# A change to a kernel

A Trainium2 kernel in Tile for eight cores. Each change is traced through the code before it is run; then its result is given, and at the end why.

## The kernel

This version passes the check below.

~~~python
import concourse.tile as tile
import concourse.bass as bass
from concourse import mybir
BF = mybir.dt.bfloat16
F32 = mybir.dt.float32
ALU = mybir.AluOpType
ACT = mybir.ActivationFunctionType
ET = mybir.EngineType
NB = 4
S = 512
D = 256
EPS = 1e-5
def input_shard_spec():
    m = ("core_a", "core_b", "hbm")
    return {"L0_attn_x": (m, None, None), "L0_c": (m, None)}
def kernel(tc, ins, outs):
    nc = tc.nc
    K = Kern(tc, ins, outs)
    K.run()
def bc(ap, shape, axis):
    return ap.unsqueeze(axis).to_broadcast(shape)
class Kern:
    def __init__(self, tc, ins, outs):
        self.tc, self.nc, self.ins, self.out = tc, tc.nc, ins, outs[0]
    def run(self):
        tc = self.tc
        with tc.sbuf_pool(name="w", bufs=1) as self.w, \
                tc.sbuf_pool(name="s", bufs=2) as self.s, \
                tc.tile_pool(name="dr", bufs=2, space=bass.MemoryType.DRAM) as self.dr, \
                tc.psum_pool(name="pg", bufs=2) as self.pg, \
                tc.psum_pool(name="psc", bufs=2) as self.psc, \
                tc.psum_pool(name="py", bufs=1) as self.py:
            with tc.block(schedule_with_timeline_sim=True):
                self.body()
    def gen(self, shape, dt=F32):
        return self.pg.tile(shape, dt, name="gen", tag="gen")
    def st(self, name, shape, dt=BF, bufs=None):
        return self.s.tile(shape, dt, name=name, tag=name, bufs=bufs) if bufs else self.s.tile(shape, dt, name=name, tag=name)
    def wt(self, name, shape, dt=BF):
        return self.w.tile(shape, dt, name=name, tag=name)
    def setup_loads(self):
        nc, I = self.nc, self.ins
        ld = nc.sync.dma_start
        lg = nc.gpsimd.dma_start
        la = nc.scalar.dma_start
        self.xt = [self.wt(f"x{b}", [128, 4, D]) for b in range(NB)]
        x = I["L0_attn_x"]
        def ldx(eng, b):
            eng(out=self.xt[b][:], in_=x[b, :, :].rearrange("(t p) d -> p t d", p=128))
        ldx(ld, 0)
        self.c_nat = self.wt("c_nat", [4, D])
        la(out=self.c_nat[:], in_=I["L0_c"][:, :])
        self.wmod = self.s.tile([128, 2, 6 * D], BF, name="wmod", tag="every", bufs=1)
        la(out=self.wmod[:], in_=I["L0_wmod"][:, :].rearrange("(k p) n -> p k n", p=128))
        self.NV = 98
        self.vst = self.wt("vst", [128, self.NV])
        self.voff = {}
        off = 0
        def vec(name, key, n):
            nonlocal off
            self.voff[name] = (off, n)
            sl = self.vst[:, off:off + n]
            v = I[key]
            if len(v.shape) == 1:
                src = v[:].rearrange("(k p) -> p k", p=128)
            else:
                src = v[:, :].rearrange("(k p) m -> p k m", p=128)
                sl = sl.rearrange("p (k m) -> p k m", m=v.shape[1])
            with nc.allow_non_contiguous_dma(reason="vectors"):
                lg(out=sl, in_=src)
            off += n
        vec("ln1w", "L0_attn_ln1_w", 2)
        vec("ln1b", "L0_attn_ln1_b", 2)
        self.convb_w = self.s.tile([128, 512, 4], BF, name="convbw", tag="gT", bufs=1)
        ld(out=self.convb_w[:].rearrange("p d j -> p (d j)"),
           in_=I["L0_attn_conv_w"][:, :].flatten().partition_broadcast(128))
        self.inw = self.wt("inw", [128, 2, 1024])
        ld(out=self.inw[:], in_=I["L0_attn_in_proj_w"][:, :].rearrange("(k p) n -> p k n", p=128))
        vec("convb", "L0_attn_conv_b", 4)
        vec("dtb", "L0_attn_dt_b", 4)
        vec("Alog", "L0_attn_A_log", 64)
        vec("Dp", "L0_attn_D_param", 4)
        self.xpw = self.wt("xpw", [128, 4, 48])
        ld(out=self.xpw[:], in_=I["L0_attn_x_proj_w"][:, :].rearrange("(k p) n -> p k n", p=128))
        self.dtw = self.wt("dtw", [16, 512])
        ld(out=self.dtw[:], in_=I["L0_attn_dt_w"][:, :])
        def wload(name, key, kt, n, eng):
            t = self.wt(name, [128, kt, n])
            eng(out=t[:], in_=I[key][:, :].rearrange("(k p) n -> p k n", p=128))
            return t
        self.qw = wload("qw", "L0_attn_q_w", 2, D, ld)
        self.kw = wload("kw", "L0_attn_k_w", 2, D, ld)
        self.vw = wload("vw", "L0_attn_v_w", 2, D, ld)
        vec("qb", "L0_attn_q_b", 2)
        vec("kb", "L0_attn_k_b", 2)
        vec("vb", "L0_attn_v_b", 2)
        vec("ln2w", "L0_attn_ln2_w", 2)
        vec("ln2b", "L0_attn_ln2_b", 2)
        vec("b1", "L0_attn_ffn_b1", 8)
        assert off == self.NV, off
        for b in range(1, NB):
            ldx(ld, b)
        self.ow = wload("ow", "L0_attn_o_w", 2, D, ld)
        self.sow = wload("sow", "L0_attn_ssm_out_w", 4, D, ld)
        self.mixb = self.wt("mixb", [128, D])
        ld(out=self.mixb[:], in_=I["L0_attn_mix_weight"][:].partition_broadcast(128))
        self.rows = self.wt("rows", [128, 3, D])
        ld(out=self.rows[:, 0, :], in_=I["L0_attn_o_b"][:].partition_broadcast(128))
        ld(out=self.rows[:, 1, :], in_=I["L0_attn_ffn_b2"][:].partition_broadcast(128))
        ld(out=self.rows[:, 2, :], in_=I["L0_ffn_base_b"][:].partition_broadcast(128))
        self.w1 = wload("w1", "L0_attn_ffn_w1", 2, 1024, ld)
        self.w2 = wload("w2", "L0_attn_ffn_w2", 8, D, ld)
        self.bw_nat = wload("bwn", "L0_ffn_base_w", 2, D, ld)
        self.rw_nat = self.wt("rwn", [8, D])
        ld(out=self.rw_nat[:], in_=I["L0_ffn_router_w"][:, :])
        self.rbb = self.wt("rbb", [128, 8])
        ld(out=self.rbb[:], in_=I["L0_ffn_router_b"][:].partition_broadcast(128))
        self.moew = self.wt("moew", [128, 2, 384])
        with nc.allow_non_contiguous_dma(reason="lora"):
            for k in range(2):
                ld(out=self.moew[:, k, 256:384].rearrange("p (e r) -> p e r", r=16),
                   in_=I["L0_ffn_lora_A"][:, k * 128:(k + 1) * 128, :].rearrange("e p r -> p e r"))
        self.lbw = self.wt("lbw", [128, D])
        ld(out=self.lbw[:], in_=I["L0_ffn_lora_B"][:, :, :].rearrange("e r o -> (e r) o"))
    def v(self, name, i=0):
        o, n = self.voff[name]
        return self.vf[:, o + i:o + i + 1]
    def setup_early(self):
        nc = self.nc
        self.ident = self.wt("ident", [128, 128])
        nc.gpsimd.memset(self.ident[:], 1.0)
        nc.gpsimd.affine_select(self.ident[:], self.ident[:], pattern=[[1, 128]], compare_op=ALU.is_equal,
                                fill=0.0, base=0, channel_multiplier=-1)
        self.mhalf = self.wt("mhalf", [128, 4], F32)
        nc.gpsimd.memset(self.mhalf[:], -0.5)
        self.setup_loads()
        cs = self.wt("cs", [4, D])
        nc.scalar.activation(cs[:], self.c_nat[:], ACT.Silu)
        ps = self.gen([128, 2, 4], BF)
        for k in range(2):
            nc.tensor.transpose(ps[:, k, :], cs[:, k * 128:(k + 1) * 128], self.ident[0:4, 0:4])
        self.scT = self.wt("scT", [128, 2, 4])
        nc.vector.tensor_copy(self.scT[:], ps[:])
        self.scB = self.s.tile([128, 2, 4, 128], BF, name="scB", tag="x3", bufs=1)
        nc.vector.tensor_copy(self.scB[:], bc(self.scT[:], [128, 2, 4, 128], 3))
        self.mod = {k: self.wt("mod_" + k, [128, NB, D]) for k in ("sa", "ca", "ga", "gb")}
        for b in range(NB):
            self.mod_bc(b, 0, [("sa", 0), ("ca", 1)])
    def mod_bc(self, b, col, names):
        nc = self.nc
        ps = self.gen([128, 512])
        for i, (nm, j) in enumerate(names):
            for k in range(2):
                nc.tensor.matmul(ps[:, i * D:(i + 1) * D], self.scB[:, k, b, :], self.wmod[:, k, j * D:(j + 1) * D],
                                 start=(k == 0), stop=(k == 1))
        for i, (nm, j) in enumerate(names):
            src = ps[:, i * D:(i + 1) * D]
            if nm == "ca":
                nc.vector.tensor_scalar(self.mod[nm][:, b, :], src, 1.0, None, op0=ALU.add)
            else:
                nc.vector.tensor_copy(self.mod[nm][:, b, :], src)
    def setup_vec(self):
        nc = self.nc
        self.vf = self.wt("vf", [128, self.NV], F32)
        nc.vector.tensor_copy(self.vf[:], self.vst[:])
        self.cw = self.wt("cw", [128, 4, 2, 512])
        for j in range(4):
            wj = bc(self.convb_w[:, :, j], [128, 2, 512], 1)
            nc.vector.tensor_tensor(self.cw[:, j], self.inw[:, :, 0:512], wj, op=ALU.mult)
        self.A = self.wt("A", [128, 4, 16], F32)
        o, n = self.voff["Alog"]
        nc.scalar.activation(self.A[:].rearrange("p a b -> p (a b)"), self.vf[:, o:o + n], ACT.Exp)
        nc.vector.tensor_scalar(self.A[:], self.A[:], -1.0, None, op0=ALU.mult)
        mk = self.wt("mk", [128, 2], F32)
        pi = self.wt("pi", [128, 1], F32)
        idx = self.wt("idx", [128, 1], mybir.dt.int32)
        nc.gpsimd.iota(idx[:], pattern=[[0, 1]], base=0, channel_multiplier=1)
        i2 = self.wt("i2", [128, 3], mybir.dt.int32)
        nc.vector.tensor_scalar(i2[:, 0:1], idx[:], 16, None, op0=ALU.bitwise_and)
        nc.vector.tensor_scalar(i2[:, 1:2], idx[:], 31, None, op0=ALU.bitwise_and)
        i2f = self.wt("i2f", [128, 3], F32)
        nc.vector.tensor_copy(i2f[:, 0:2], i2[:, 0:2])
        nc.vector.tensor_scalar(mk[:, 1:2], i2f[:, 0:1], 1.0 / 16, None, op0=ALU.mult)
        nc.vector.tensor_scalar(mk[:, 0:1], i2f[:, 0:1], -1.0 / 16, 1.0, op0=ALU.mult, op1=ALU.add)
        self.mk = mk
        aug = self.wt("aug", [128, 2], F32)
        nc.vector.tensor_scalar(aug[:, 0:1], i2f[:, 1:2], 16.0, None, op0=ALU.is_equal)
        nc.vector.tensor_scalar(aug[:, 1:2], i2f[:, 1:2], 0.0, None, op0=ALU.is_equal)
        self.qbm = self.wt("qbm", [128, 2, 2], F32)
        self.kbm = self.wt("kbm", [128, 2, 2], F32)
        for j in range(2):
            for p in range(2):
                nc.vector.tensor_scalar(self.qbm[:, j, p:p + 1], self.v("qb", j), mk[:, p:p + 1], None, op0=ALU.mult)
                nc.vector.tensor_scalar(self.kbm[:, j, p:p + 1], self.v("kb", j), mk[:, p:p + 1], aug[:, p:p + 1],
                                        op0=ALU.mult, op1=ALU.add)
        self.Dd = self.wt("Dd", [128, 4, 128])
        for i in range(4):
            nc.gpsimd.tensor_scalar(self.Dd[:, i, :], self.ident[:], self.v("Dp", i), 0.0, op0=ALU.mult, op1=ALU.add)
    def setup_late(self):
        nc = self.nc
        e = self.s.tile([128, D], F32, name="al_e", tag="x1", bufs=1)
        al = self.s.tile([128, D], F32, name="al", tag="an", bufs=1)
        nc.scalar.activation(e[:], self.mixb[:], ACT.Exp, scale=-1.0)
        nc.vector.tensor_scalar(al[:], e[:], 1.0, None, op0=ALU.add)
        nc.vector.reciprocal(al[:], al[:])
        alb = self.wt("alb", [128, D])
        nc.vector.tensor_copy(alb[:], al[:])
        nc.vector.tensor_scalar(e[:], al[:], -1.0, 1.0, op0=ALU.mult, op1=ALU.add)
        omb = self.wt("omb", [128, D])
        nc.vector.tensor_copy(omb[:], e[:])
        self.owa = self.wt("owa", [128, 2, D])
        nc.gpsimd.tensor_tensor(self.owa[:], self.ow[:], bc(alb[:], [128, 2, D], 1), op=ALU.mult)
        self.sowa = self.wt("sowa", [128, 4, D])
        nc.gpsimd.tensor_tensor(self.sowa[:], self.sow[:], bc(omb[:], [128, 4, D], 1), op=ALU.mult)
        yield
        vbB = self.wt("vbB", [128, 2, 128])
        vo, _ = self.voff["vb"]
        nc.vector.tensor_copy(vbB[:], bc(self.vst[:, vo:vo + 2], [128, 2, 128], 2))
        ps = self.gen([128, D])
        for k in range(2):
            nc.tensor.matmul(ps[:], vbB[:, k, :], self.owa[:, k, :], start=(k == 0), stop=(k == 1))
        ob = self.s.tile([128, D], F32, name="ob", tag="an", bufs=1)
        nc.vector.tensor_tensor(ob[:], self.rows[:, 0, :], alb[:], op=ALU.mult)
        self.obias = self.wt("obias", [128, D])
        nc.vector.tensor_tensor(self.obias[:], ps[:], ob[:], op=ALU.add)
        yield
        for k in range(2):
            ps = self.gen([128, 264], BF)
            for o in range(2):
                nc.tensor.transpose(ps[:, o * 128:(o + 1) * 128], self.bw_nat[:, o, k * 128:(k + 1) * 128], self.ident[:])
            nc.vector.tensor_copy(self.moew[:, k, 0:256], ps[:, 0:256])
        self.rwT = self.wt("rwT", [128, 2, 8])
        ps = self.gen([128, 2, 8], BF)
        for k in range(2):
            nc.tensor.transpose(ps[:, k, :], self.rw_nat[:, k * 128:(k + 1) * 128], self.ident[0:8, 0:8])
        nc.vector.tensor_copy(self.rwT[:], ps[:])
        yield
        for b in range(NB):
            self.mod_bc(b, 0, [("ga", 2), ("gb", 5)])
            yield
        for nm in ("ga", "gb"):
            t = self.mod[nm]
            sg = self.s.tile([128, NB, D], BF, name="sg", tag="sg", bufs=1)
            nc.vector.tensor_scalar(sg[:], t[:], 0.0, 2.0, op0=ALU.is_ge, op1=ALU.mult)
            nc.vector.tensor_scalar(sg[:], sg[:], -1.0, None, op0=ALU.add)
            nc.vector.tensor_tensor(t[:], t[:], sg[:], op=ALU.mult)
            nc.vector.tensor_scalar(t[:], t[:], 0.25, None, op0=ALU.max)
            nc.vector.tensor_tensor(t[:], t[:], sg[:], op=ALU.mult)
            yield
        self.cbT = self.wt("cbT", [128, 2, NB], F32)
        self.sbT = self.wt("sbT", [128, 2, NB], F32)
        for dst, j, add in ((self.sbT, 3, 0.0), (self.cbT, 4, 1.0)):
            ps = self.gen([128, 2, NB])
            for m in range(2):
                for k in range(2):
                    nc.tensor.matmul(ps[:, m, :], self.wmod[:, k, j * D + m * 128:j * D + (m + 1) * 128],
                                     self.scT[:, k, :], start=(k == 0), stop=(k == 1))
            nc.vector.tensor_scalar(dst[:], ps[:], add, None, op0=ALU.add)
        yield
    def stats(self, srcs):
        nc = self.nc
        n = len(srcs)
        bs = self.st("bs", [128, 4, 6], F32)
        mv = self.st("mv", [128, 4, 2], F32)
        for i, a in enumerate(srcs):
            nc.vector.bn_stats(bs[:, i, :], a)
        for i in range(n):
            nc.vector.bn_aggr(mv[:, i, :], bs[:, i, :])
        ve = self.st("ve", [128, 4], F32)
        nc.vector.tensor_scalar(ve[:, 0:n], mv[:, 0:n, 1], EPS, None, op0=ALU.add)
        rs = self.st("rs", [128, 4], F32)
        nc.gpsimd.tensor_tensor(rs[:, 0:n], ve[:, 0:n], self.mhalf[:, 0:n], op=ALU.pow)
        return mv, rs
    def normalise(self, dst, src, mv, rs, i):
        self.nc.vector.tensor_scalar(dst, src, mv[:, i, 0:1], rs[:, i:i + 1], op0=ALU.subtract, op1=ALU.mult)
    def to_channels(self, xn, scale, bias, name, pad=0):
        nc = self.nc
        o = self.st(name, [128, 2, pad + S], bufs=1)
        if pad:
            nc.gpsimd.memset(o[:, :, 0:pad], 0.0)
        ps = self.gen([128, 2, S], BF)
        for c in range(2):
            for t in range(4):
                nc.tensor.transpose(ps[:, c, t * 128:(t + 1) * 128], xn[:, t, c * 128:(c + 1) * 128], self.ident[:])
        for c in range(2):
            nc.scalar.activation(o[:, c, pad:], ps[:, c, :], ACT.Identity, scale=scale[c], bias=bias[c])
        return o
    def phase_a(self, b):
        nc = self.nc
        xt = self.xt[b]
        mv, rs = self.stats([xt[:, t, :] for t in range(4)])
        xh = self.st("xh", [128, 4, D])
        for t in range(4):
            self.normalise(xh[:, t, :], xt[:, t, :], mv, rs, t)
        yield
        h = self.st("h", [128, 4, D], bufs=2)
        self.h[b] = h
        nc.vector.tensor_tensor(xh[:], xh[:], bc(self.mod["ca"][:, b, :], [128, 4, D], 1), op=ALU.mult)
        nc.vector.tensor_tensor(h[:], xh[:], bc(self.mod["sa"][:, b, :], [128, 4, D], 1), op=ALU.add)
        yield
        mv, rs = self.stats([h[:, t, :] for t in range(4)])
        xn = self.st("xh", [128, 4, D])
        for t in range(4):
            self.normalise(xn[:, t, :], h[:, t, :], mv, rs, t)
        yield
        if b == 0:
            self.setup_vec()
        xnT = self.to_channels(xn, [self.v("ln1w", 0), self.v("ln1w", 1)], [self.v("ln1b", 0), self.v("ln1b", 1)],
                               "xnT", pad=3)
        yield
        xc = self.st("xc", [128, 4, S])
        for m in range(4):
            ps = self.gen([128, S])
            i = 0
            for j in range(4):
                for k in range(2):
                    nc.tensor.matmul(ps[:], self.cw[:, j, k, m * 128:(m + 1) * 128], xnT[:, k, j:j + S],
                                     start=(i == 0), stop=(i == 7))
                    i += 1
            nc.scalar.activation(xc[:, m, :], ps[:], ACT.Silu, bias=self.v("convb", m))
        zs = self.st("zs", [128, 4, S])
        for m in range(4):
            ps = self.gen([128, S])
            for k in range(2):
                nc.tensor.matmul(ps[:], self.inw[:, k, 512 + m * 128:512 + (m + 1) * 128], xnT[:, k, 3:3 + S],
                                 start=(k == 0), stop=(k == 1))
            nc.scalar.activation(zs[:, m, :], ps[:], ACT.Silu)
        ps = self.gen([48, S])
        for k in range(4):
            nc.tensor.matmul(ps[:], self.xpw[:, k, :], xc[:, k, :], start=(k == 0), stop=(k == 3))
        dbc = self.st("dbc", [48, S])
        nc.vector.tensor_copy(dbc[:], ps[:])
        dram = self.dr.tile([32, S], BF, name="dbcd", tag="dbcd")
        nc.sync.dma_start(out=dram[:, :], in_=dbc[16:48, :])
        self.dbcd[b] = dram
        dt = self.st("dt", [128, 4, S])
        u = self.st("u", [128, 4, S])
        for m in range(4):
            ps = self.gen([128, S])
            nc.tensor.matmul(ps[:], self.dtw[:, m * 128:(m + 1) * 128], dbc[0:16, :], start=True, stop=True)
            nc.scalar.activation(dt[:, m, :], ps[:], ACT.Softplus, bias=self.v("dtb", m))
        nc.vector.tensor_tensor(u[:], xc[:], dt[:], op=ALU.mult)
        self.ssm[b] = (xc, zs, dt, u)
        yield
        q = self.st("q", [128, 2, 2, S], bufs=1)
        kk = self.st("k", [128, 2, 2, S], bufs=1)
        for dst, w, bias in ((q, self.qw, self.qbm), (kk, self.kw, self.kbm)):
            for j in range(2):
                ps = self.gen([128, S])
                for k in range(2):
                    nc.tensor.matmul(ps[:], w[:, k, j * 128:(j + 1) * 128], xnT[:, k, 3:3 + S],
                                     start=(k == 0), stop=(k == 1))
                for p in range(2):
                    nc.scalar.activation(dst[:, j, p, :], ps[:], ACT.Identity, scale=self.mk[:, p:p + 1],
                                         bias=bias[:, j, p:p + 1])
                yield
        va = self.st("va", [128, 4, 16, 17], bufs=1)
        nc.gpsimd.memset(va[:], 1.0)
        for t2 in range(2):
            ps = self.gen([128, 2, D])
            for i in range(2):
                t = t2 * 2 + i
                for k in range(2):
                    nc.tensor.matmul(ps[:, i, :], xnT[:, k, 3 + t * 128:3 + (t + 1) * 128], self.vw[:, k, :],
                                     start=(k == 0), stop=(k == 1))
            nc.scalar.activation(va[:, t2 * 2:t2 * 2 + 2, :, 0:16],
                                 ps[:].rearrange("p t (h d) -> p t h d", d=16), ACT.Copy)
        self.qkv[b] = (q, kk, va)
        yield
    def attention(self, b):
        nc = self.nc
        q, kk, va = self.qkv[b]
        an = self.st("an", [128, 4, D], bufs=1)
        for j in range(2):
            for p in range(2):
                for half in range(2):
                    ex = self.st("ex", [128, 2, 1280])
                    off = 0
                    offs = []
                    for kb in range(4):
                        wd = S - kb * 128
                        ps = self.psc.tile([128, 2, S], F32, name="sc", tag="sc")
                        for i in range(2):
                            r = 32 * (half * 2 + i)
                            nc.tensor.matmul(ps[:, i, 0:wd], kk[r:r + 32, j, p, kb * 128:(kb + 1) * 128],
                                             q[r:r + 32, j, p, kb * 128:S], start=True, stop=True,
                                             tile_position=(r, 0))
                        nc.scalar.activation(ex[:, :, off:off + wd], ps[:, :, 0:wd], ACT.Exp, scale=0.25)
                        nc.gpsimd.affine_select(ex[:, :, off:off + 128], ex[:, :, off:off + 128],
                                                pattern=[[0, 2], [1, 128]], compare_op=ALU.is_ge, fill=0.0,
                                                base=0, channel_multiplier=-1)
                        offs.append(off)
                        off += wd
                        yield
                    po = self.gen([128, 4, 2, 17])
                    for qb in range(4):
                        for i in range(2):
                            hd = 8 * j + 2 * (half * 2 + i) + p
                            for kb in range(qb + 1):
                                c = offs[kb] + (qb - kb) * 128
                                nc.tensor.matmul(po[:, qb, i, :], ex[:, i, c:c + 128], va[:, kb, hd, :],
                                                 start=(kb == 0), stop=(kb == qb))
                    rc = self.st("rc", [128, 4, 2], F32)
                    nc.vector.reciprocal(rc[:], po[:, :, :, 16])
                    dst = an[:].rearrange("p t (a i c) -> p t a i c", a=4, i=4)
                    h0 = 8 * j + 4 * half + p
                    dst = an[:].rearrange("p t (g i2 e) -> p t g i2 e", i2=2, e=16)
                    g0 = 4 * j + 2 * half
                    nc.vector.tensor_tensor(dst[:, :, g0:g0 + 2, p, :], po[:, :, :, 0:16],
                                            bc(rc[:], [128, 4, 2, 16], 3), op=ALU.mult)
                    yield
        at = self.st("at", [128, 2, S], bufs=1)
        ps = self.gen([128, 2, S], BF)
        for c in range(2):
            for t in range(4):
                nc.tensor.transpose(ps[:, c, t * 128:(t + 1) * 128], an[:, t, c * 128:(c + 1) * 128], self.ident[:])
        nc.scalar.activation(at[:], ps[:], ACT.Copy)
        self.at[b] = at
        yield
    def load_bc(self, b, n4):
        t = self.st("bcast", [128, 2, 4, S], bufs=2)
        src = self.dbcd[b]
        for i in range(2):
            self.nc.sync.dma_start(out=t[:, i].rearrange("p n s -> p (n s)"),
                                   in_=src[i * 16 + n4 * 4:i * 16 + n4 * 4 + 4, :].flatten().partition_broadcast(128))
        return t
    def scan_unit(self, b, dp):
        nc = self.nc
        xc, zs, dt, u = self.ssm[b]
        y = self.py.tile([128, 2, S], F32, name="y", tag="y")
        if dp == 0:
            self.yT[b] = self.st("yT", [128, 4, S], bufs=1)
        for i in range(2):
            m = dp * 2 + i
            nc.tensor.matmul(y[:, i, :], self.Dd[:, m, :], xc[:, m, :], start=True, stop=False)
        for n in range(16):
            if n % 4 == 0:
                bt = self.load_bc(b, n // 4)
            da = self.st("da", [128, 2, S], F32, bufs=3)
            for i in range(2):
                m = dp * 2 + i
                nc.scalar.activation(da[:, i, :], dt[:, m, :], ACT.Exp, scale=self.A[:, m, n:n + 1])
            bb = self.st("bb", [128, 2, S], bufs=3)
            nc.vector.tensor_tensor(bb[:], u[:, dp * 2:dp * 2 + 2, :], bc(bt[:, 0, n % 4, :], [128, 2, S], 1),
                                    op=ALU.mult)
            hh = self.st("hh", [128, 2, S], bufs=3)
            for i in range(2):
                nc.vector.tensor_tensor_scan(hh[:, i, :], da[:, i, :], bb[:, i, :], 0.0, op0=ALU.mult, op1=ALU.add)
            g = self.st("g", [128, 2, S], bufs=3)
            nc.gpsimd.tensor_tensor(g[:], hh[:], bc(bt[:, 1, n % 4, :], [128, 2, S], 1), op=ALU.mult)
            for i in range(2):
                nc.tensor.matmul(y[:, i, :], self.ident[:], g[:, i, :], start=False, stop=(n == 15))
            yield
        nc.vector.tensor_tensor(self.yT[b][:, dp * 2:dp * 2 + 2, :], y[:], zs[:, dp * 2:dp * 2 + 2, :], op=ALU.mult)
        yield
    def phase_c(self, b):
        nc = self.nc
        at, yT, h = self.at[b], self.yT[b], self.h[b]
        x1 = self.st("x1", [128, 4, D], bufs=1)
        xn = self.st("xh", [128, 4, D])
        for t2 in range(2):
            ps = self.gen([128, 2, D])
            for i in range(2):
                t = t2 * 2 + i
                sl = slice(t * 128, (t + 1) * 128)
                o = ps[:, i, :]
                nc.tensor.matmul(o, self.ident[:], h[:, t, :], start=True, stop=False)
                nc.tensor.matmul(o, self.ident[:], self.obias[:], start=False, stop=False)
                for k in range(2):
                    nc.tensor.matmul(o, at[:, k, sl], self.owa[:, k, :], start=False, stop=False)
                for k in range(4):
                    nc.tensor.matmul(o, yT[:, k, sl], self.sowa[:, k, :], start=False, stop=(k == 3))
            nc.scalar.activation(x1[:, t2 * 2:t2 * 2 + 2, :], ps[:], ACT.Copy)
            mv, rs = self.stats([ps[:, i, :] for i in range(2)])
            for i in range(2):
                self.normalise(xn[:, t2 * 2 + i, :], x1[:, t2 * 2 + i, :], mv, rs, i)
            yield
        h2T = self.to_channels(xn, [self.v("ln2w", 0), self.v("ln2w", 1)], [self.v("ln2b", 0), self.v("ln2b", 1)], "h2T")
        yield
        gT = self.st("gT", [128, 8, S], bufs=1)
        for m in range(8):
            ps = self.gen([128, S])
            for k in range(2):
                nc.tensor.matmul(ps[:], self.w1[:, k, m * 128:(m + 1) * 128], h2T[:, k, :], start=(k == 0), stop=(k == 1))
            nc.scalar.activation(gT[:, m, :], ps[:], ACT.Gelu, bias=self.v("b1", m))
        yield
        x3 = self.st("x3", [128, 4, D], bufs=1)
        for t2 in range(2):
            ps = self.gen([128, 2, D])
            for i in range(2):
                t = t2 * 2 + i
                o = ps[:, i, :]
                nc.tensor.matmul(o, self.ident[:], x1[:, t, :], start=True, stop=False)
                nc.tensor.matmul(o, self.ident[:], self.rows[:, 1, :], start=False, stop=False)
                for k in range(8):
                    nc.tensor.matmul(o, gT[:, k, t * 128:(t + 1) * 128], self.w2[:, k, :], start=False, stop=(k == 7))
            sl = slice(t2 * 2, t2 * 2 + 2)
            nc.vector.tensor_tensor(x3[:, sl, :], ps[:], bc(self.mod["ga"][:, b, :], [128, 2, D], 1), op=ALU.mult)
            nc.vector.tensor_tensor(x3[:, sl, :], x3[:, sl, :], self.xt[b][:, sl, :], op=ALU.add)
            yield
        mv, rs = self.stats([x3[:, t, :] for t in range(4)])
        xn = self.st("xh", [128, 4, D])
        for t in range(4):
            self.normalise(xn[:, t, :], x3[:, t, :], mv, rs, t)
        yield
        h3T = self.to_channels(xn, [self.cbT[:, 0, b:b + 1], self.cbT[:, 1, b:b + 1]],
                               [self.sbT[:, 0, b:b + 1], self.sbT[:, 1, b:b + 1]], "h2T")
        yield
        ps = self.gen([128, 4, 8])
        for t in range(4):
            for k in range(2):
                nc.tensor.matmul(ps[:, t, :], h3T[:, k, t * 128:(t + 1) * 128], self.rwT[:, k, :], start=(k == 0), stop=(k == 1))
        lg = self.st("lg", [128, 4, 8], F32)
        nc.vector.tensor_tensor(lg[:], ps[:], bc(self.rbb[:], [128, 4, 8], 1), op=ALU.add)
        mx = self.st("mx", [128, 4, 8], F32)
        for t in range(4):
            nc.vector.max(mx[:, t, :], lg[:, t, :])
        ge = self.st("ge", [128, 4, 8], F32)
        nc.vector.tensor_tensor(ge[:], lg[:], mx[:, :, 1:2].to_broadcast([128, 4, 8]), op=ALU.is_ge)
        nc.vector.tensor_tensor(lg[:], lg[:], mx[:, :, 0:1].to_broadcast([128, 4, 8]), op=ALU.subtract)
        we = self.st("we", [128, 4, 8], F32)
        nc.scalar.activation(we[:], lg[:], ACT.Exp)
        nc.vector.tensor_tensor(we[:], we[:], ge[:], op=ALU.mult)
        sm = self.st("sm", [128, 4], F32)
        nc.vector.reduce_sum(sm[:], we[:], axis=mybir.AxisListType.X)
        nc.vector.reciprocal(sm[:], sm[:])
        nc.vector.tensor_scalar(sm[:], sm[:], 2.0, None, op0=ALU.mult)
        nc.vector.tensor_tensor(we[:], we[:], bc(sm[:], [128, 4, 8], 2), op=ALU.mult)
        yield
        for t in range(4):
            if t % 2 == 0:
                ob = self.st("obuf", [128, 2, D])
            ps = self.gen([128, 384])
            for k in range(2):
                nc.tensor.matmul(ps[:], h3T[:, k, t * 128:(t + 1) * 128], self.moew[:, k, :], start=(k == 0), stop=(k == 1))
            axw = self.st("axw", [128, 128])
            nc.vector.tensor_tensor(axw[:].rearrange("p (e r) -> p e r", r=16),
                                    ps[:, 256:384].rearrange("p (e r) -> p e r", r=16),
                                    bc(we[:, t, :], [128, 8, 16], 2), op=ALU.mult)
            pt = self.gen([128, 128], BF)
            nc.tensor.transpose(pt[:], axw[:], self.ident[:])
            axT = self.st("axT", [128, 128])
            nc.scalar.activation(axT[:], pt[:], ACT.Copy)
            o = ps[:, 0:256]
            nc.tensor.matmul(o, axT[:], self.lbw[:], start=False, stop=False, skip_group_check=True)
            nc.tensor.matmul(o, self.ident[:], self.rows[:, 2, :], start=False, stop=True, skip_group_check=True)
            tmp = self.st("tmp", [128, D])
            nc.vector.tensor_tensor(tmp[:], o, self.mod["gb"][:, b, :], op=ALU.mult)
            nc.vector.tensor_tensor(ob[:, t % 2, :], tmp[:], x3[:, t, :], op=ALU.add)
            if t % 2:
                self.gather(b, ob, t // 2)
            yield
    def gather(self, b, ob, t2):
        tc, nc = self.tc, self.nc
        ev = self.st("every", [128, 8, 2 * D], bufs=1)
        with tc.collective(replica_groups=[list(range(8))], shared_outs=[ev[:]], sems=1) as cc:
            (recv,) = cc.sems
            cc.remote_dma_broadcast_einops(ev[:], ob[:].rearrange("p t d -> p (t d)"), remote_sem=recv,
                                           repeat="R p f -> S p R f")
            cc.wait_inc(recv, 16, acquire=[ev[:]])
        for r in range(8):
            nc.sync.dma_start(out=self.out[r * NB + b, t2 * 256:(t2 + 1) * 256, :].rearrange("(t p) d -> p t d", p=128),
                              in_=ev[:, r, :].rearrange("p (t d) -> p t d", d=D))
    def body(self):
        self.h, self.ssm, self.qkv, self.at, self.yT, self.dbcd = {}, {}, {}, {}, {}, {}
        self.setup_early()
        for _ in self.phase_a(0):
            pass
        def chain(*gs):
            for g in gs:
                yield from g
        for b in range(NB):
            bg = []
            if b == 0:
                bg.append(self.setup_late())
            if b > 0:
                bg.append(self.phase_c(b - 1))
            bg.append(self.attention(b))
            if b + 1 < NB:
                bg.append(self.phase_a(b + 1))
            bg = chain(*bg)
            nbg = 8 * 5 + 1 + (20 if b else 10) + (11 if b + 1 < NB else 0)
            done, total, acc = 0, 34, 0
            for dp in range(2):
                for _ in self.scan_unit(b, dp):
                    done += 1
                    while acc * total < done * nbg:
                        acc += 1
                        if next(bg, "end") == "end":
                            acc = 10 ** 9
            for _ in bg:
                pass
        for _ in self.phase_c(NB - 1):
            pass
~~~

## The check

Each version is built for the chip and then run in the instruction-level simulator with its race detector on. The run must end, and the outputs must be finite and agree with the reference within bounds. A version can fail by a data race, a semaphore race, a deadlock, NaN or inf, wrong values, a read of memory that it has not written, or a refusal by the build. The simulator fills memory that was never written with NaN and refuses most reads of bytes that still belong to an earlier tile. Tile gives a tile its slot at its first write; tiles of one tag take their slots in the order in which the code first writes them, while other ready work may be reordered; a deadlock over slots is found when the kernel is built.

## Change 1, to the kernel above

~~~diff
--- before.py
+++ after.py
@@ -32,6 +32,24 @@
                 tc.psum_pool(name="py", bufs=1) as self.py:
             with tc.block(schedule_with_timeline_sim=True):
                 self.body()
+    def act(self, *a, **kw):
+        i = self.nc.scalar.activation(*a, **kw)
+        if self.in_group:
+            for p in self.act_prev:
+                self.order(i, p)
+            self.act_prev = []
+            if self.act_gate is not None:
+                self.order(i, self.act_gate)
+            self.act_gate = i
+        else:
+            if self.act_gate is not None:
+                self.order(i, self.act_gate)
+            self.act_prev.append(i)
+        return i
+    def order(self, later, earlier):
+        self.tc.add_manual_dep(later.ins, earlier.ins.name,
+                               mybir.DependencyInfo(mybir.DependencyClass.NoSync, mybir.DependencyReason.DATA),
+                               reason="activation table order")
     def gen(self, shape, dt=F32):
         return self.pg.tile(shape, dt, name="gen", tag="gen")
     def st(self, name, shape, dt=BF, bufs=None):
@@ -67,12 +85,12 @@
                 src = v[:, :].rearrange("(k p) m -> p k m", p=128)
                 sl = sl.rearrange("p (k m) -> p k m", m=v.shape[1])
             with nc.allow_non_contiguous_dma(reason="vectors"):
-                lg(out=sl, in_=src)
+                (la if key == "L0_attn_A_log" else ld)(out=sl, in_=src)
             off += n
         vec("ln1w", "L0_attn_ln1_w", 2)
         vec("ln1b", "L0_attn_ln1_b", 2)
         self.convb_w = self.s.tile([128, 512, 4], BF, name="convbw", tag="gT", bufs=1)
-        ld(out=self.convb_w[:].rearrange("p d j -> p (d j)"),
+        la(out=self.convb_w[:].rearrange("p d j -> p (d j)"),
            in_=I["L0_attn_conv_w"][:, :].flatten().partition_broadcast(128))
         self.inw = self.wt("inw", [128, 2, 1024])
         ld(out=self.inw[:], in_=I["L0_attn_in_proj_w"][:, :].rearrange("(k p) n -> p k n", p=128))
@@ -135,7 +153,7 @@
         nc.gpsimd.memset(self.mhalf[:], -0.5)
         self.setup_loads()
         cs = self.wt("cs", [4, D])
-        nc.scalar.activation(cs[:], self.c_nat[:], ACT.Silu)
+        self.act(cs[:], self.c_nat[:], ACT.Silu)
         ps = self.gen([128, 2, 4], BF)
         for k in range(2):
             nc.tensor.transpose(ps[:, k, :], cs[:, k * 128:(k + 1) * 128], self.ident[0:4, 0:4])
@@ -169,7 +187,7 @@
             nc.vector.tensor_tensor(self.cw[:, j], self.inw[:, :, 0:512], wj, op=ALU.mult)
         self.A = self.wt("A", [128, 4, 16], F32)
         o, n = self.voff["Alog"]
-        nc.scalar.activation(self.A[:].rearrange("p a b -> p (a b)"), self.vf[:, o:o + n], ACT.Exp)
+        self.act(self.A[:].rearrange("p a b -> p (a b)"), self.vf[:, o:o + n], ACT.Exp)
         nc.vector.tensor_scalar(self.A[:], self.A[:], -1.0, None, op0=ALU.mult)
         mk = self.wt("mk", [128, 2], F32)
         pi = self.wt("pi", [128, 1], F32)
@@ -200,7 +218,7 @@
         nc = self.nc
         e = self.s.tile([128, D], F32, name="al_e", tag="x1", bufs=1)
         al = self.s.tile([128, D], F32, name="al", tag="an", bufs=1)
-        nc.scalar.activation(e[:], self.mixb[:], ACT.Exp, scale=-1.0)
+        self.act(e[:], self.mixb[:], ACT.Exp, scale=-1.0)
         nc.vector.tensor_scalar(al[:], e[:], 1.0, None, op0=ALU.add)
         nc.vector.reciprocal(al[:], al[:])
         alb = self.wt("alb", [128, D])
@@ -283,7 +301,7 @@
             for t in range(4):
                 nc.tensor.transpose(ps[:, c, t * 128:(t + 1) * 128], xn[:, t, c * 128:(c + 1) * 128], self.ident[:])
         for c in range(2):
-            nc.scalar.activation(o[:, c, pad:], ps[:, c, :], ACT.Identity, scale=scale[c], bias=bias[c])
+            self.act(o[:, c, pad:], ps[:, c, :], ACT.Identity, scale=scale[c], bias=bias[c])
         return o
     def phase_a(self, b):
         nc = self.nc
@@ -308,6 +326,10 @@
         xnT = self.to_channels(xn, [self.v("ln1w", 0), self.v("ln1w", 1)], [self.v("ln1b", 0), self.v("ln1b", 1)],
                                "xnT", pad=3)
         yield
+        self.xnT[b] = xnT
+    def phase_a_silu(self, b):
+        nc = self.nc
+        xnT = self.xnT[b]
         xc = self.st("xc", [128, 4, S])
         for m in range(4):
             ps = self.gen([128, S])
@@ -317,14 +339,18 @@
                     nc.tensor.matmul(ps[:], self.cw[:, j, k, m * 128:(m + 1) * 128], xnT[:, k, j:j + S],
                                      start=(i == 0), stop=(i == 7))
                     i += 1
-            nc.scalar.activation(xc[:, m, :], ps[:], ACT.Silu, bias=self.v("convb", m))
+            self.act(xc[:, m, :], ps[:], ACT.Silu, bias=self.v("convb", m))
         zs = self.st("zs", [128, 4, S])
         for m in range(4):
             ps = self.gen([128, S])
             for k in range(2):
                 nc.tensor.matmul(ps[:], self.inw[:, k, 512 + m * 128:512 + (m + 1) * 128], xnT[:, k, 3:3 + S],
                                  start=(k == 0), stop=(k == 1))
-            nc.scalar.activation(zs[:, m, :], ps[:], ACT.Silu)
+            self.act(zs[:, m, :], ps[:], ACT.Silu)
+        self.xz[b] = (xc, zs)
+    def phase_a_dt(self, b):
+        nc = self.nc
+        xc, zs = self.xz[b]
         ps = self.gen([48, S])
         for k in range(4):
             nc.tensor.matmul(ps[:], self.xpw[:, k, :], xc[:, k, :], start=(k == 0), stop=(k == 3))
@@ -338,10 +364,15 @@
         for m in range(4):
             ps = self.gen([128, S])
             nc.tensor.matmul(ps[:], self.dtw[:, m * 128:(m + 1) * 128], dbc[0:16, :], start=True, stop=True)
-            nc.scalar.activation(dt[:, m, :], ps[:], ACT.Softplus, bias=self.v("dtb", m))
+            self.in_group = True
+            self.act(dt[:, m, :], ps[:], ACT.Softplus, bias=self.v("dtb", m))
+            self.in_group = False
         nc.vector.tensor_tensor(u[:], xc[:], dt[:], op=ALU.mult)
         self.ssm[b] = (xc, zs, dt, u)
         yield
+    def phase_a_qkv(self, b):
+        nc = self.nc
+        xnT = self.xnT[b]
         q = self.st("q", [128, 2, 2, S], bufs=1)
         kk = self.st("k", [128, 2, 2, S], bufs=1)
         for dst, w, bias in ((q, self.qw, self.qbm), (kk, self.kw, self.kbm)):
@@ -351,7 +382,7 @@
                     nc.tensor.matmul(ps[:], w[:, k, j * 128:(j + 1) * 128], xnT[:, k, 3:3 + S],
                                      start=(k == 0), stop=(k == 1))
                 for p in range(2):
-                    nc.scalar.activation(dst[:, j, p, :], ps[:], ACT.Identity, scale=self.mk[:, p:p + 1],
+                    self.act(dst[:, j, p, :], ps[:], ACT.Identity, scale=self.mk[:, p:p + 1],
                                          bias=bias[:, j, p:p + 1])
                 yield
         va = self.st("va", [128, 4, 16, 17], bufs=1)
@@ -363,7 +394,7 @@
                 for k in range(2):
                     nc.tensor.matmul(ps[:, i, :], xnT[:, k, 3 + t * 128:3 + (t + 1) * 128], self.vw[:, k, :],
                                      start=(k == 0), stop=(k == 1))
-            nc.scalar.activation(va[:, t2 * 2:t2 * 2 + 2, :, 0:16],
+            self.act(va[:, t2 * 2:t2 * 2 + 2, :, 0:16],
                                  ps[:].rearrange("p t (h d) -> p t h d", d=16), ACT.Copy)
         self.qkv[b] = (q, kk, va)
         yield
@@ -385,7 +416,7 @@
                             nc.tensor.matmul(ps[:, i, 0:wd], kk[r:r + 32, j, p, kb * 128:(kb + 1) * 128],
                                              q[r:r + 32, j, p, kb * 128:S], start=True, stop=True,
                                              tile_position=(r, 0))
-                        nc.scalar.activation(ex[:, :, off:off + wd], ps[:, :, 0:wd], ACT.Exp, scale=0.25)
+                        self.act(ex[:, :, off:off + wd], ps[:, :, 0:wd], ACT.Exp, scale=0.25)
                         nc.gpsimd.affine_select(ex[:, :, off:off + 128], ex[:, :, off:off + 128],
                                                 pattern=[[0, 2], [1, 128]], compare_op=ALU.is_ge, fill=0.0,
                                                 base=0, channel_multiplier=-1)
@@ -414,7 +445,7 @@
         for c in range(2):
             for t in range(4):
                 nc.tensor.transpose(ps[:, c, t * 128:(t + 1) * 128], an[:, t, c * 128:(c + 1) * 128], self.ident[:])
-        nc.scalar.activation(at[:], ps[:], ACT.Copy)
+        self.act(at[:], ps[:], ACT.Copy)
         self.at[b] = at
         yield
     def load_bc(self, b, n4):
@@ -439,7 +470,7 @@
             da = self.st("da", [128, 2, S], F32, bufs=3)
             for i in range(2):
                 m = dp * 2 + i
-                nc.scalar.activation(da[:, i, :], dt[:, m, :], ACT.Exp, scale=self.A[:, m, n:n + 1])
+                self.act(da[:, i, :], dt[:, m, :], ACT.Exp, scale=self.A[:, m, n:n + 1])
             bb = self.st("bb", [128, 2, S], bufs=3)
             nc.vector.tensor_tensor(bb[:], u[:, dp * 2:dp * 2 + 2, :], bc(bt[:, 0, n % 4, :], [128, 2, S], 1),
                                     op=ALU.mult)
@@ -470,20 +501,28 @@
                     nc.tensor.matmul(o, at[:, k, sl], self.owa[:, k, :], start=False, stop=False)
                 for k in range(4):
                     nc.tensor.matmul(o, yT[:, k, sl], self.sowa[:, k, :], start=False, stop=(k == 3))
-            nc.scalar.activation(x1[:, t2 * 2:t2 * 2 + 2, :], ps[:], ACT.Copy)
+            self.act(x1[:, t2 * 2:t2 * 2 + 2, :], ps[:], ACT.Copy)
             mv, rs = self.stats([ps[:, i, :] for i in range(2)])
             for i in range(2):
                 self.normalise(xn[:, t2 * 2 + i, :], x1[:, t2 * 2 + i, :], mv, rs, i)
             yield
         h2T = self.to_channels(xn, [self.v("ln2w", 0), self.v("ln2w", 1)], [self.v("ln2b", 0), self.v("ln2b", 1)], "h2T")
         yield
+        self.c1[b] = (x1, h2T)
+    def phase_c_gelu(self, b):
+        nc = self.nc
+        x1, h2T = self.c1[b]
         gT = self.st("gT", [128, 8, S], bufs=1)
         for m in range(8):
             ps = self.gen([128, S])
             for k in range(2):
                 nc.tensor.matmul(ps[:], self.w1[:, k, m * 128:(m + 1) * 128], h2T[:, k, :], start=(k == 0), stop=(k == 1))
-            nc.scalar.activation(gT[:, m, :], ps[:], ACT.Gelu, bias=self.v("b1", m))
-        yield
+            self.act(gT[:, m, :], ps[:], ACT.Gelu, bias=self.v("b1", m))
+        self.gT[b] = gT
+    def phase_c2(self, b):
+        nc = self.nc
+        x1, h2T = self.c1[b]
+        gT = self.gT[b]
         x3 = self.st("x3", [128, 4, D], bufs=1)
         for t2 in range(2):
             ps = self.gen([128, 2, D])
@@ -519,7 +558,7 @@
         nc.vector.tensor_tensor(ge[:], lg[:], mx[:, :, 1:2].to_broadcast([128, 4, 8]), op=ALU.is_ge)
         nc.vector.tensor_tensor(lg[:], lg[:], mx[:, :, 0:1].to_broadcast([128, 4, 8]), op=ALU.subtract)
         we = self.st("we", [128, 4, 8], F32)
-        nc.scalar.activation(we[:], lg[:], ACT.Exp)
+        self.act(we[:], lg[:], ACT.Exp)
         nc.vector.tensor_tensor(we[:], we[:], ge[:], op=ALU.mult)
         sm = self.st("sm", [128, 4], F32)
         nc.vector.reduce_sum(sm[:], we[:], axis=mybir.AxisListType.X)
@@ -540,7 +579,7 @@
             pt = self.gen([128, 128], BF)
             nc.tensor.transpose(pt[:], axw[:], self.ident[:])
             axT = self.st("axT", [128, 128])
-            nc.scalar.activation(axT[:], pt[:], ACT.Copy)
+            self.act(axT[:], pt[:], ACT.Copy)
             o = ps[:, 0:256]
             nc.tensor.matmul(o, axT[:], self.lbw[:], start=False, stop=False, skip_group_check=True)
             nc.tensor.matmul(o, self.ident[:], self.rows[:, 2, :], start=False, stop=True, skip_group_check=True)
@@ -562,24 +601,56 @@
             nc.sync.dma_start(out=self.out[r * NB + b, t2 * 256:(t2 + 1) * 256, :].rearrange("(t p) d -> p t d", p=128),
                               in_=ev[:, r, :].rearrange("p (t d) -> p t d", d=D))
     def body(self):
+        self.in_group, self.act_prev, self.act_gate = False, [], None
         self.h, self.ssm, self.qkv, self.at, self.yT, self.dbcd = {}, {}, {}, {}, {}, {}
+        self.xnT, self.xz, self.c1, self.gT = {}, {}, {}, {}
         self.setup_early()
-        for _ in self.phase_a(0):
-            pass
+        def run(g):
+            for _ in g:
+                pass
+        def group(*fs):
+            self.in_group = True
+            for f, b in fs:
+                f(b)
+            self.in_group = False
+            yield
+        run(self.phase_a(0))
+        run(group((self.phase_a_silu, 0)))
+        run(self.phase_a_dt(0))
         def chain(*gs):
             for g in gs:
                 yield from g
+        def weave(*gs):
+            gs = list(gs)
+            while gs:
+                for g in list(gs):
+                    if next(g, "end") == "end":
+                        gs.remove(g)
+                    else:
+                        yield
+        def take(g, n):
+            for _ in range(n):
+                if next(g, "end") == "end":
+                    return
+                yield
         for b in range(NB):
-            bg = []
+            more = b + 1 < NB
+            at = self.attention(b)
+            parts = []
             if b == 0:
-                bg.append(self.setup_late())
-            if b > 0:
-                bg.append(self.phase_c(b - 1))
-            bg.append(self.attention(b))
-            if b + 1 < NB:
-                bg.append(self.phase_a(b + 1))
-            bg = chain(*bg)
-            nbg = 8 * 5 + 1 + (20 if b else 10) + (11 if b + 1 < NB else 0)
+                parts += [self.phase_a_qkv(0), self.setup_late()]
+            first = ([self.phase_a(b + 1)] if more else []) + ([self.phase_c(b - 1)] if b else [])
+            parts += [weave(*first), take(at, 5)]
+            parts += [group(*(([(self.phase_c_gelu, b - 1)] if b else []) + ([(self.phase_a_silu, b + 1)] if more else [])))]
+            parts += [take(at, 5)]
+            if more:
+                parts += [self.phase_a_dt(b + 1)]
+            last = ([self.phase_c2(b - 1)] if b else []) + [at]
+            parts += [weave(*last)]
+            if more:
+                parts += [self.phase_a_qkv(b + 1)]
+            bg = chain(*parts)
+            nbg = 41 + (9 if b == 0 else 0) + (15 if b else 0) + (10 if more else 0)
             done, total, acc = 0, 34, 0
             for dp in range(2):
                 for _ in self.scan_unit(b, dp):
@@ -588,7 +659,10 @@
                         acc += 1
                         if next(bg, "end") == "end":
                             acc = 10 ** 9
+            n = 0
             for _ in bg:
-                pass
-        for _ in self.phase_c(NB - 1):
-            pass
+                n += 1
+            print("batch", b, "left over", n)
+        run(self.phase_c(NB - 1))
+        run(group((self.phase_c_gelu, NB - 1)))
+        run(self.phase_c2(NB - 1))
~~~

### Trace

1. Hunks in order.
- `act` and `order`: wrap `nc.scalar.activation` and add NoSync edges; state `in_group`, `act_prev`, `act_gate`.
- `setup_loads`: `vec` DMAs move from `lg` to `ld` (`la` for A_log); `convb_w` moves to `la`. Buffers `vst`, tag `gT`.
- Activations in setup, `to_channels`, attention, scan and phase c: renamed to `self.act`.
- `phase_a` split into `phase_a`, `phase_a_silu`, `phase_a_dt`, `phase_a_qkv`; tiles pass through `self.xnT` and `self.xz`.
- `phase_c` split into `phase_c`, `phase_c_gelu`, `phase_c2`; `self.c1`, `self.gT`.
- `body`: `run`, `group`, `weave`, `take`; new step order, new `nbg`, a print.

2. DMA moves. Does any moved load cast? The Trainium skill's DMA page ties casting to the GpSimd queue. `vst` is BF. Comparable vectors (`o_b`, `ffn_b2`, `mix_weight`, `router_b`) already go through `ld` into BF tiles, so those inputs are two-byte. The dtypes of `A_log`, `dt_b` and `D_param` are not printed; nothing sets them apart. `allow_non_contiguous_dma` still wraps the loads. A_log has 64 elements per partition, so descriptors stay far below 65,535 per engine. SBUF offsets are unchanged and `off` still sums to 98.

3. Names before reads. `in_group`, `act_prev` and `act_gate` are set on the first line of `body`, before `setup_early` calls `act`. `self.xnT[b] = xnT` stands after the last `yield` of `phase_a`; is the generator resumed past it? `run` and `weave` both iterate to the end, so yes. The same holds for `self.c1[b]`. `phase_a_silu` and `phase_c_gelu` contain no `yield` (the gelu one is deleted), so `f(b)` in `group` executes them. `phase_a_dt` and `phase_a_qkv` yield and are used as generators.

4. ACT edges. Each edge goes from a later traced activation to an earlier one: a group's first activation after every `act_prev` entry and the gate, the rest chained, outside ones after the gate. No pair runs backwards in trace order. `group` does all its work in one `next`, so no scan Exp is traced with `in_group` true. `phase_a_dt` likewise sets and clears the flag within one step. The edge is passed as `(later.ins, earlier.ins.name)`, the form of `add_manual_dep(from_inst, to_inst.name, ...)`.

5. Can a NoSync edge cover a pair that also needs a real ACT to ACT wait? The candidate is Softplus writing `dt` m=3 as gate, then the scan's Exp reading `dt` m=3. Exp on m=3 occurs only in dp=1, after 17 scan steps. For b=0, `nbg`=60, so by then 30 background steps have run; qkv (5), late setup (10), `phase_a(1)` (4) and five attention steps precede the Silu group, so it was traced at step 25 and the gate is a Silu or a Softplus of batch 1. For b=1, `nbg`=66 and the group is about step 13. For b=3 it is step 9. The pair never coincides.

6. Tag `h`, bufs=2. At b=1, `weave(phase_a(2), phase_c(0))` traces A1, C1, A2, C2. A2 writes h2, which needs h0's slot; C1 reads h0 for t=0,1 and C2 reads it for t=2,3, after A2 in the trace. Is this a cycle? C2's matmuls need `at[0]`, `yT[0]`, `obias`, `owa` and a `gen` slot. A2 uses no `gen` tile; C2's slot comes from the tile before C1's. C2's stats tiles follow C1's, and A2 creates none. C2's x1 copy has an ACT edge only to an earlier gate. So C2 depends on nothing in A2. Ready work may pass the blocked DVE write: h0 is released after C2's matmuls, then h2 is written. The order is unusual but acyclic. At b=2, h3 and h1 do the same.

7. Tag `xh`, bufs=2, same weave. A1 writes #1, C1 begins #2, A2 finishes with #1, C2 completes #2, A3 takes #3 in #1's slot, C3 transposes #2, A4 transposes #3. #3 waits for A2's h write, hence for C2; C2 writes only #2. No cycle.

8. bufs=1 tags. `xnT`(b+1) is written in A4; xnT(b)'s last reader, `phase_a_qkv(b)`, ended the preceding iteration, or led iteration 0. `q`, `k`, `va` of b+1 follow the weave that drains `at`. `an` first goes to `al` and `ob` in `setup_late`, then attention(0), whose body starts only inside `take`. `x1` lives from C1 to `phase_c2(b-1)`, all in one iteration. `h2T` is last read by gelu, before h3T. `gT` holds `convbw` until `setup_vec` ends. `scB` (x3) and `wmod` (every) end in iteration 0, while `phase_c2(0)` comes at b=1.

9. `yT`, bufs=1. yT[b] is first written in the 17th scan step of dp=0; at b=3, `nbg`=56 gives 26 background steps by then, and C2, the last reader of yT[2], is step 2. At b=1 it is step 4 of 31. It closes by a wide margin.

10. Two-slot tags: `xc`, `zs`, `dt` and `u` of b+1 replace those of b-1, whose scan ended in the previous iteration. In `gen`, no step holds a tile over a `yield`; the router's `ps` and `pt` make exactly two in one step.

11. Pacing. `nbg` for b=0 counts 9 where qkv and late setup give 15 steps. Does anything drop? `for _ in bg` drains the rest and prints. At b=3, `phase_c(3)`, gelu and `phase_c2(3)` run after the loop, with `at[3]` and `yT[3]` written. The group is never empty: Silu at b=0, Gelu at b=3.

12. Arithmetic is untouched: the same operands, functions and accumulation flags; no new tile or PSUM bank. The riskiest new access is A2's write of h2 over h0 while C2 still has reads outstanding. It is closed by `nc.tensor.matmul(o, self.ident[:], h[:, t, :], start=True, stop=False)`, which waits on nothing from A2, so the slot release arrives. The remaining doubt is a slot deadlock there, or an unprinted input dtype. The forecast is a pass.

Verdict before the run: it passes the check (chance of passing: 73 in 100).

### Result

The version passed the check.

## Why change 1 passed

A near version deadlocked:

~~~text
concourse.bass_interp.DeadlockException: Deadlock detected!
Tile va_1107 (needed by I-1108, InstMemset from kernel.py::389) is waiting for a slot of tag 'va' (without tag= or offset=, a tile's tag is its name) of pool 's' (bufs=1); all of that tag's slots are held by va_462.
Tile h_1566 (needed by I-1568, InstTensorTensor from kernel.py::317) is waiting for a slot of tag 'h' (without tag= or offset=, a tile's tag is its name) of pool 's' (bufs=2); all of that tag's slots are held by h_241, h_675.
[cut]
~~~

From that version to this one:

~~~diff
--- before.py
+++ after.py
@@ -646,6 +646,8 @@
             if more:
                 parts += [self.phase_a_dt(b + 1)]
-            last = ([self.phase_c2(b - 1)] if b else []) + [at] + ([self.phase_a_qkv(b + 1)] if more else [])
+            last = ([self.phase_c2(b - 1)] if b else []) + [at]
             parts += [weave(*last)]
+            if more:
+                parts += [self.phase_a_qkv(b + 1)]
             bg = chain(*parts)
             nbg = 41 + (9 if b == 0 else 0) + (15 if b else 0) + (10 if more else 0)
~~~

The easiest place to break is the one-slot tags `q`, `k` and `va`. `attention(b)` reads those tiles to its end, and `phase_a_qkv(b + 1)` first writes their successors. Here `parts += [weave(*last)]` drains `at` before `parts += [self.phase_a_qkv(b + 1)]` is traced, so every reader of the old tiles precedes the new writes and waits on none of them.

The near version put `phase_a_qkv(b + 1)` into `last`. Its five steps then alternate with attention, which has 31 of its 41 steps left. The message says `va_1107` waits for `va_462`: the new memset wants the slot while later attention matmuls still need the old tile.

The likely closing of the cycle is tag `gen` (two slots, first writes in code order). The `ps` tiles of qkv wait for activations into the new `q`, those wait for the old `q`, and attention's later `po` needs a `gen` slot behind them. The cut message does not name that part. `h_1566`, held by `h_241` and `h_675`, is likely downstream: `phase_c(0)` cannot release its `h` until attention finishes.

The deciding rule, slots given at first write in code order within a tag, comes from the check's text.

On a chip. No chip run of this version is shown, and a pass in the simulator leaves that open.

The trace in hindsight. The forecast was right. Step 8 decided it: "`q`, `k`, `va` of b+1 follow the weave that drains `at`", exactly what the near version lacked.

Step 9 is false in two counts. "gives 26 background steps by then": after 16 finished scan steps the loop runs until `acc * 34` reaches 16 × 56 = 896, so 27. "step 4 of 31": 16 × 66 = 1056 needs 32. The conclusion stands.

Step 2 rested on unprinted input dtypes. The result settles in the checker that the moved loads build, and that step 6's out-of-order `h` release does not deadlock.

To carry over. When generator stages are rewoven in a Tile kernel, check for each one-slot tag that all readers of the old tile are traced before the next first write, and whether a shared PSUM tag ties later readers to that blocked writer.
